# A change to a kernel

A Trainium2 kernel in raw Bass. Each change is traced through the code before it is run; then its result is given, and at the end why.

## The inputs

The reference program's inputs, by name, type and shape:

~~~text
x: float32 [64, 55, 55, 96]
L0_conv_raw_kernel: float32 [96, 25, 25]
L0_conv_bias: float32 [96]
L1_attn_w1: float32 [192, 96]
L1_attn_bn1_gamma: float32 [192]
L1_attn_bn1_beta: float32 [192]
L1_attn_bn1_mean: float32 [192]
L1_attn_bn1_var: float32 [192]
L1_attn_r: float32 [192, 192]
L1_attn_i: float32 [192, 192]
L1_attn_rb: float32 [192]
L1_attn_ib: float32 [192]
L1_attn_w2: float32 [96, 192]
L1_attn_bn2_gamma: float32 [96]
L1_attn_bn2_beta: float32 [96]
L1_attn_bn2_mean: float32 [96]
L1_attn_bn2_var: float32 [96]
L1_ffn_W1: float32 [384, 96]
L1_ffn_b1: float32 [384]
L1_ffn_W2: float32 [96, 384]
L1_ffn_b2: float32 [96]
~~~

## The kernel

This version passes the check below. Parts that the changes do not touch are left out, as marked.

~~~python
from contextlib import ExitStack
import numpy as np
import concourse.bass as bass
from concourse import mybir
ALU = mybir.AluOpType
ACT = mybir.ActivationFunctionType
F32 = mybir.dt.float32
F16 = mybir.dt.float16
F8 = mybir.dt.float8e5
B = 64
R = 55
C = 96
H = 192
HH = H // 2
F = 384
FM = F // 128
RAWK = 25
KT = 9
DIL = 3
BN_EPS = 1e-5
LN_EPS = 1e-5
GR = 6
GC = 19
GP = GR * GC
HALO = KT // 2
TROWS = 3 * GR
TW = TROWS * GC
E = 8
EC = C // E
CG = 2
NG = EC // CG
RING = 3
DEEP = 4
ITEMS = 2 * B
BLK = 3
KINDS = ((0, 18, ((1, 0, 18), (0, 0, 10), (2, 8, 18))),
         (HALO, 10, ((1, 4, 14), (0, 4, 10), (2, 8, 14))))
def conv_items(x):
    cols = [len(range(xr, R, DIL)) for xr in range(DIL)]
    v = np.zeros((2, BLK * GR, GC, C, DIL, 2, B), np.float32)
    for xr in range(DIL):
        for n in range(2):
            v[0, :, :cols[xr], :, xr, n] = x[:, n + 1::DIL, xr::DIL].transpose(1, 2, 3, 0)
            rows = x[:, 0::DIL, xr::DIL].transpose(1, 2, 3, 0)
            first = 10 * n - HALO
            lo, hi = max(0, first), min(GC, first + BLK * GR)
            v[1, lo - first:hi - first, :cols[xr], :, xr, n] = rows[lo:hi]
    v = v.reshape(2, BLK, GR, GC, C // CG, CG, DIL, ITEMS)
    return np.ascontiguousarray(v.transpose(0, 4, 2, 3, 5, 6, 1, 7)).reshape(2, C // CG, GP, CG * DIL * BLK * ITEMS)
def conv_bands(raw):
    out = np.zeros((128, C, TROWS, GC), np.float32)
    for r in range(GR):
        for xx in range(GC):
            for a in range(KT):
                for b in range(KT):
                    row, col = r - (a - HALO) + GR, xx - (b - HALO)
                    if 0 <= col < GC and (a, b) != (HALO, HALO):
                        out[r * GC + xx, :, row, col] = raw[:, DIL * a, DIL * b]
    return np.ascontiguousarray(out.reshape(128, E, EC * TW).transpose(1, 0, 2))
U = 121
S = 25
N = U * S
KH = U // 2 + 1
PAIRS_K = (KH + 1) // 2
SLOTS = PAIRS_K + 1
M = 4 * SLOTS
Q = 4 * S
NS = 8
CHUNKS = NS * B
CHUNK = (0, 4, 7, 10, 13, 16, 19, 22, 25)
MIXED = (0, 4, 8, 12, 16, 20, 24, 28, 31)
GROUP = (0, 8, 16, 24, 31)
PART = (0, 5, 10, 15, 20, 25)
JC = 4
KC = 8
TOK = JC * U
AR = 3
XR = 3
OR = 3
SCALE = -2
TURN = -1
GATE = 10
JOIN = 12
MIX = 14
INV = 15
ROWS = 29
RES = 30
NORM = 39
TURN2 = 40
UP = 41
DOWN = 42
FIRST = -9
LAST = CHUNKS + DOWN + 1
def tokens(n):
    return CHUNK[n % NS], CHUNK[n % NS + 1]
def pairs_of(n):
    return MIXED[n % NS], MIXED[n % NS + 1]
def halves(n):
    c0, c1 = tokens(n)
    return (c0, c0 + 2), (c0 + 2, c1)
def here(n):
    return 0 <= n < CHUNKS
def upto(n):
    return max(0, min(n, CHUNKS))
# ... lines 105 to 129 left out
def conv_stage(nc, xh, bands, cb, identity, x1):
    with ExitStack() as ctx:
        def sb(name, shape, dt=F32):
            return ctx.enter_context(nc.sbuf_tensor(name, shape, dt))
        def sem(name):
            return ctx.enter_context(nc.semaphore(name))
# ... lines 136 to 140 left out
        ps = [ctx.enter_context(nc.psum_tensor(f"cps{s}", [128, 512], F32)) for s in range(2 * DEEP)]
# ... lines 142 to 150 left out
        PASSES = 2 * E
        PER = EC * DIL
        STEP = CG * DIL
        GK = GP // 16 * 16
        LOADS = 16 * (1 + GP - GK)
        def parts(k):
            return [(n * 6, n * 6 + 6) for n in range(3)] if k == 0 else [(0, 5), (5, 10)]
        def on_dve(t, n):
            return t == PASSES - 1 and n == 1
        def image_rows(k, e, n, r0, r1):
            if k == 0:
                y0, nr = DIL * r0 + n + 1, r1 - r0
            else:
                y0, nr = DIL * (10 * n + r0), min(r1, GC - 10 * n) - r0
            return nr, slice(y0, y0 + DIL * (nr - 1) + 1, DIL)
        def biases_before(t, n):
            return sum(len(parts(u % 2)) for u in range(t)) + n + 1
        block = ctx.enter_context(nc.Block())
        @block.sync
        def _(sp):
            def load_taps(e):
                if e >= 2:
                    sp.wait_ge(lat_done, 2 * PER * (e - 1))
                sp.dma_start(toep[e % 2][:, :, :],
                             bands[e].rearrange("p (c t) -> p c t", c=EC)).then_inc(toep_in[e % 2], 16)
            def store(t, n):
                e, k = t // 2, t % 2
                r0, r1 = parts(k)[n]
                if on_dve(t, n):
                    sp.wait_ge(biased[1], 1)
                else:
                    sp.wait_ge(biased[0], biases_before(t, n))
                for h in range(2):
                    nr, ys = image_rows(k, e, h, r0, r1)
                    sp.dma_start(x1[e].rearrange("b (y x) c -> b y (x c)", y=R)[:, ys, :],
                                 xo[k][e % 2][h * B:(h + 1) * B, r0:r0 + nr, :, :]
                                 .rearrange("p r x c -> p r (x c)")).then_inc(stored[k][e % 2], 16)
            load_taps(0)
            for t in range(PASSES):
                e, k = t // 2, t % 2
                for g in range(NG):
                    n = t * NG + g
                    if n >= RING:
                        sp.wait_ge(lat_done, STEP * (n - RING + 1))
                    v = xin[n % RING][:, :, :, :, :].rearrange("p c x q i -> p (c x q i)")
                    sp.dma_start(v[0:GK, :], xh[k, e * NG + g, 0:GK]).then_inc(x_in[n % RING], 16)
                    for r in range(GK, GP):
                        sp.dma_start(v[r:r + 1, :].rearrange("p (s n) -> p s n", s=16),
                                     xh[k, e * NG + g, r:r + 1].rearrange("p (s n) -> p s n", s=16)).then_inc(x_in[n % RING], 16)
                    if k == 0 and g == 3 and e + 1 < E:
                        load_taps(e + 1)
                    if g == 1 and t >= 2 and k == 0:
                        store(t - 2, 2)
                    if g >= 4 and t:
                        store(t - 1, g - 4)
            store(PASSES - 2, 2)
            for n in range(len(parts(1))):
                store(PASSES - 1, n)
            for k in range(2):
                for s in range(2):
                    sp.wait_ge(stored[k][s], 32 * len(parts(k)) * E // 2)
        @block.scalar
        def _(act):
            act.dma_start(cbias[:, :], cb.rearrange("(a c) -> a c", a=1).broadcast_to([128, C])).then_inc(cb_in, 16)
            act.dma_start(unit[:, :], identity[0:GP, 0:GP]).then_inc(unit_in, 16)
            for t in range(PASSES):
                e, k = t // 2, t % 2
                o0, rows, _ = KINDS[k]
                if e >= 2:
                    act.wait_ge(stored[k][e % 2], 32 * len(parts(k)) * (e // 2))
                for n in range(PER):
                    m, xr = t * PER + n, n % DIL
                    cols = len(range(xr, R, DIL))
                    turned_x = ps[2 * (m % DEEP) + 1][:, o0 * GC:(o0 + rows) * GC]
                    act.wait_ge(lat_done, m + 1)
                    nc.scalar.activation(xo[k][e % 2][:, :, xr::DIL, n // DIL],
                                         turned_x.rearrange("p (r x) -> p r x", r=rows)[:, :, 0:cols],
                                         ACT.Copy).then_inc(copied, 1)
        def add_bias(engine, t, n):
            e, k = t // 2, t % 2
            r0, r1 = parts(k)[n]
            v = xo[k][e % 2][:, r0:r1, :, :].rearrange("p r x c -> p (r x) c")
            cbe = cbias[:, e * EC:(e + 1) * EC].unsqueeze(1).broadcast_to([128, (r1 - r0) * R, EC])
            return engine.tensor_tensor(v, v, cbe, ALU.add)
        @block.gpsimd
        def _(pool):
            pool.wait_ge(cb_in, 16)
            for t in range(PASSES):
                pool.wait_ge(gated, PER * (t + 1))
                for n in range(len(parts(t % 2))):
                    if not on_dve(t, n):
                        add_bias(nc.gpsimd, t, n).then_inc(biased[0], 1)
        @block.vector
        def _(dve):
            for t in range(PASSES):
                e, k = t // 2, t % 2
                rows = KINDS[k][1]
                for n in range(PER):
                    m, xr = t * PER + n, n % DIL
                    cols = len(range(xr, R, DIL))
                    lat = ps[2 * (m % DEEP)][:, 0:rows * GC].rearrange("p (r x) -> p r x", r=rows)[:, :, 0:cols]
                    v = xo[k][e % 2][:, :, xr::DIL, n // DIL]
                    dve.wait_ge(copied, m + 1)
                    nc.vector.scalar_tensor_tensor(v, lat, 1.0, v, ALU.add, ALU.mult).then_inc(gated, 1)
            dve.wait_ge(gated, PER * PASSES)
            dve.wait_ge(cb_in, 16)
            add_bias(nc.vector, PASSES - 1, 1).then_inc(biased[1], 1)
        @block.tensor
        def _(pe):
            pe.wait_ge(unit_in, 16)
            for t in range(PASSES):
                e, k = t // 2, t % 2
                o0, _, blocks = KINDS[k]
                if k == 0:
                    pe.wait_ge(toep_in[e % 2], 16 * (e // 2 + 1))
                for n in range(PER):
                    m, c, xr = t * PER + n, n // DIL, n % DIL
                    g = t * NG + c // CG
                    if n % STEP == 0:
                        pe.wait_ge(x_in[g % RING], LOADS * (g // RING + 1))
                    if m >= DEEP:
                        pe.wait_ge(gated, m - DEEP + 1)
                    for i, (q, r0, r1) in enumerate(blocks):
                        at = r0 - GR * q + GR
                        xb = xin[g % RING][0:GP, c % CG, xr, q, :]
                        last = nc.tensor.matmul(ps[2 * (m % DEEP)][:, (r0 - o0) * GC:(r1 - o0) * GC], xb,
                                                toep[e % 2][0:GP, c, at * GC:(at + r1 - r0) * GC],
                                                start=(i == 0), stop=(i == BLK - 1))
                        last = nc.tensor.transpose(ps[2 * (m % DEEP) + 1][:, q * GP:(q + 1) * GP], xb, unit[:, :])
                    last.then_inc(lat_done, 1)
def mixer_stage(nc, x1, p, a_d, g_d, out):
    with ExitStack() as ctx:
        def sb(name, shape, dt=F32):
            return ctx.enter_context(nc.sbuf_tensor(name, shape, dt))
        def sem(name):
            return ctx.enter_context(nc.semaphore(name))
        fa = sb("fa", [U, M])
        fb = sb("fb", [Q, PAIRS_K, Q])
        ib = sb("ib", [Q, PAIRS_K, Q])
        ia = sb("ia", [M, U])
        ident = sb("ident", [128, 128])
        w1t = sb("w1t", [C + 1, H])
        w2t = sb("w2t", [HH + 1, 2, C])
        rd = sb("rd", [HH, 2])
        nrd = sb("nrd", [HH, 2])
        idg = sb("idg", [HH, 2])
        rb = sb("rb", [HH, 2])
        ibias = sb("ibias", [HH, 2])
        w1q = sb("w1q", [C, F], F8)
        w2q = sb("w2q", [128, FM, C], F8)
        b1q = sb("b1q", [128, FM])
        b2q = sb("b2q", [U, C], F16)
        tok = [sb(f"tok{s}", [U, E, S, EC]) for s in range(2)]
        toks = [sb(f"toks{s}", [U, JC, C + 1]) for s in range(2)]
        xnt = [sb(f"xnt{s}", [C + 1, JC, U]) for s in range(2)]
        hid = [sb(f"hid{s}", [U, 2, H]) for s in range(2)]
        arow = [sb(f"arow{s}", [M, JC, H]) for s in range(AR)]
        acol = sb("acol", [Q, PAIRS_K, H])
        spec = sb("spec", [HH + 1, 2, PAIRS_K, Q])
        gc = [sb(f"gc{s}", [HH, KC, Q // 2]) for s in range(2)]
        gq = [sb(f"gq{s}", [HH, KC, Q // 2]) for s in range(2)]
        gv = [sb(f"gv{s}", [HH, KC, Q // 2]) for s in range(2)]
        mixed = sb("mixed", [Q, SLOTS, C])
        grow = sb("grow", [M, S, C])
        t_res = sb("t_res", [U, S, C])
        t2 = [sb(f"t2{s}", [U, S, C]) for s in range(2)]
        t8 = t_res[:, :, :].rearrange("p s c -> p (s c)").rearrange("p (e s c) -> p e s c", e=E, s=S)
        ident8 = sb("ident8", [U, U], F8)
        xn2 = [sb(f"xn2{s}", [U, JC, C], F8) for s in range(2)]
        xq = [sb(f"xq{s}", [C, TOK], F8) for s in range(XR)]
        y16 = [sb(f"y16{s}", [128, FM, TOK], F16) for s in range(2)]
        hq = [sb(f"hq{s}", [128, FM, TOK + 8], F8) for s in range(2)]
        z16 = [sb(f"z16{s}", [U, JC, C], F16) for s in range(2)]
        o_sb = [sb(f"o_sb{s}", [U, JC, C]) for s in range(OR)]
        bn = sb("bn", [U, 2 * S, 6])
        mean2 = [sb(f"mean{s}", [U, 2 * S]) for s in range(2)]
        rstd = [sb(f"rstd{s}", [U, 2 * S]) for s in range(2)]
        diff = sb("diff", [U, 2 * S])
        var = sb("var", [U, 2 * S])
        sq = sb("sq", [U, 2 * S])
        ps = ctx.enter_context(nc.psum_tensor("ps", [128, 8, 512], F32))
        with ExitStack() as wctx:
            def wsem(name):
                return wctx.enter_context(nc.semaphore(name))
            w1n = t_res[0:HH, 0:2, :]
            w2n = t_res[0:C, 2:4, :].rearrange("p a b -> p (a b)")
            stage = wctx.enter_context(nc.sbuf_tensor("stage", [128, 700], F32))
            m1 = stage[0:128, 0:FM * C].rearrange("p (m c) -> p m c", m=FM)
            b1n = stage[0:128, 288:288 + FM]
            gam1 = stage[0:HH, 292:294]
            var1 = stage[0:HH, 294:296]
            gam2 = stage[0:C, 296:297]
            var2 = stage[0:C, 297:298]
            b8 = wctx.enter_context(nc.sbuf_tensor("b8", [128, C + 4], F8))
            m2 = t_res[0:C, 4:8, :].rearrange("p a b -> p (a b)")
            b2n = t_res[0:U, 8, :]
            rows = [spec[C:C + 1, 1, 2 * n:2 * n + 2, 0:C] for n in range(4)]
            rows2 = [spec[C:C + 1, 1, 8 + n, 0:C] for n in range(4)]
            newton = [[stage[0:HH, 300 + 2 * n:302 + 2 * n] for n in range(2)],
                      [stage[0:C, 304 + n:305 + n] for n in range(2)],
                      [spec[C:C + 1, 1, 12 + 2 * n:14 + 2 * n, 0:C] for n in range(2)],
                      [spec[C:C + 1, 1, 16 + n, 0:C] for n in range(2)]]
            w_in = wsem("w_in")
            w_var = wsem("w_var")
            w_root = wsem("w_root")
            w_step = wsem("w_step")
            w_scaled = wsem("w_scaled")
            w_turned = wsem("w_turned")
            w_set = wsem("w_set")
            LOADS = 30
            block = wctx.enter_context(nc.Block())
            @block.sync
            def _(sp):
                def ld(dst, src):
                    sp.dma_start(dst, src, allow_slow_non_contiguous=True).then_inc(w_in, 16)
                ld(fa[:, :], p["c_fa"])
                ld(fb[:, :, :], p["c_fb"])
                ld(ib[:, :, :], p["c_ib"])
                ld(ia[:, :], p["c_ia"])
                ld(ident[:, :], p["c_id"])
                ld(w1n, p["w1"].rearrange("(a p) c -> p a c", a=2))
                ld(w2n, p["w2"])
                ld(m1, p["W1"].rearrange("(m p) c -> p m c", m=FM))
                ld(m2, p["W2"])
                ld(b1n, p["b1"].rearrange("(m p) -> p m", m=FM))
                ld(b2n, p["b2"].rearrange("(a c) -> a c", a=1).broadcast_to([U, C]))
                ld(gam1, p["g1"].rearrange("(a p) -> p a", a=2))
                ld(var1, p["v1"].rearrange("(a p) -> p a", a=2))
                ld(gam2, p["g2"].rearrange("(p a) -> p a", a=1))
                ld(var2, p["v2"].rearrange("(p a) -> p a", a=1))
                for n, k in enumerate(("g1", "be1", "me1", "v1")):
                    ld(rows[n], p[k].rearrange("(o a c) -> o a c", o=1, a=2))
                for n, k in enumerate(("g2", "be2", "me2", "v2")):
                    ld(rows2[n], p[k].rearrange("(o c) -> o c", o=1))
                ld(rb[:, :], p["rb"].rearrange("(a p) -> p a", a=2))
                ld(ibias[:, :], p["ib"].rearrange("(a p) -> p a", a=2))
                for dst, k in ((rd, "r"), (idg, "i")):
                    flat = p[k].rearrange("a b -> (a b)")
                    for a in range(2):
                        at = a * HH * (H + 1)
                        ld(dst[:, a:a + 1],
                           flat[at:at + (HH - 1) * (H + 1) + 1:H + 1].rearrange("(p o) -> p o", o=1))
                sp.wait_ge(w_in, 16 * (LOADS - 1))
            @block.vector
            def _(dve):
                steps = [0]
                def then(ins):
                    steps[0] += 1
                    ins.then_inc(w_step, 1)
                    dve.wait_ge(w_step, steps[0])
                dve.wait_ge(w_in, 16 * (LOADS - 1))
                last = None
                for v, n in zip((var1, var2, rows[3], rows2[3]), newton):
                    nc.vector.tensor_scalar(n[0], v, BN_EPS, None, ALU.add)
                nc.vector.tensor_scalar(nrd[:, :], rd[:, :], -1.0, None, ALU.mult).then_inc(w_var, 1)
                dve.wait_ge(w_root, 1)
                for v, n in zip((var1, var2, rows[3], rows2[3]), newton):
                    last = nc.vector.reciprocal(v, n[1])
                then(last)
                for v, n in zip((var1, var2, rows[3], rows2[3]), newton):
                    last = nc.vector.tensor_tensor(n[1], v, v, ALU.mult)
                then(last)
                for v, n in zip((var1, var2, rows[3], rows2[3]), newton):
                    last = nc.vector.tensor_tensor(n[1], n[1], n[0], ALU.mult)
                then(last)
                for v, n in zip((var1, var2, rows[3], rows2[3]), newton):
                    last = nc.vector.tensor_scalar(n[1], n[1], -0.5, 1.5, ALU.mult, ALU.add)
                then(last)
                for v, n in zip((var1, var2, rows[3], rows2[3]), newton):
                    last = nc.vector.tensor_tensor(v, v, n[1], ALU.mult)
                then(last)
                nc.vector.tensor_tensor(gam1, gam1, var1, ALU.mult)
                nc.vector.tensor_tensor(gam2, gam2, var2, ALU.mult)
                nc.vector.tensor_tensor(rows[0], rows[0], rows[3], ALU.mult)
                then(nc.vector.tensor_tensor(rows2[0], rows2[0], rows2[3], ALU.mult))
                for a in range(2):
                    nc.vector.tensor_scalar(w1n[:, a, :], w1n[:, a, :], gam1[:, a:a + 1], None, ALU.mult)
                then(nc.vector.tensor_scalar(w2n, w2n, gam2, None, ALU.mult))
                then(nc.vector.tensor_reduce(gam1, w1n, mybir.AxisListType.X, ALU.add))
                then(nc.vector.tensor_scalar(gam1, gam1, 1.0 / C, None, ALU.mult))
                for a in range(2):
                    last = nc.vector.tensor_scalar(w1n[:, a, :], w1n[:, a, :], gam1[:, a:a + 1], None,
                                                   ALU.subtract)
                last.then_inc(w_scaled, 1)
                nc.vector.tensor_tensor(rows[2], rows[2], rows[0], ALU.mult)
                then(nc.vector.tensor_tensor(rows2[2], rows2[2], rows2[0], ALU.mult))
                nc.vector.tensor_tensor(w1t[C:C + 1, :].rearrange("p (a c) -> p a c", a=2),
                                        rows[1], rows[2], ALU.subtract)
                then(nc.vector.tensor_tensor(rows2[1], rows2[1], rows2[2], ALU.subtract))
                nc.vector.tensor_scalar(w2t[C:C + 1, 0, :], rows2[1], 2.0 * R, None, ALU.mult)
                nc.vector.tensor_copy(b8[:, 0:FM], b1n, saturate=False)
                then(nc.vector.tensor_copy(b8[0:U, 4:4 + C], b2n, saturate=False))
                nc.vector.tensor_copy(b1q[:, :], b8[:, 0:FM])
                then(nc.vector.tensor_copy(b2q[:, :], b8[0:U, 4:4 + C]))
                dve.wait_ge(w_turned, 1)
                nc.vector.tensor_copy(w1t[0:C, :], ps[0:C, 0, 0:H])
                nc.vector.tensor_copy(w2t[0:HH, :, :].rearrange("p a c -> p (a c)"), ps[0:HH, 1, 0:2 * C])
                nc.vector.tensor_copy(w1q[:, :], ps[0:C, 2, 0:F], saturate=False)
                nc.vector.tensor_copy(w2q[:, :, :].rearrange("p m c -> p (m c)"), ps[:, 3, 0:FM * C],
                                      saturate=False)
                nc.vector.tensor_copy(ident8[:, :], ident[0:U, 0:U], saturate=False)
                nc.vector.memset(mixed[:, PAIRS_K, :], 0.0)
                for v in toks:
                    nc.vector.memset(v[:, :, C:C + 1], 1.0)
                for v in y16:
                    nc.vector.memset(v[:, :, :], 0.0)
                for v in hq:
                    nc.vector.memset(v[:, :, :], 0.0)
                then(nc.vector.memset(spec[HH:HH + 1, :, :, :], 0.0))
                nc.vector.memset(spec[HH:HH + 1, 0, 0, 0:1], 1.0)
            @block.scalar
            def _(act):
                act.wait_ge(w_var, 1)
                for n in newton:
                    last = nc.scalar.activation(n[1], n[0], ACT.Sqrt)
                last.then_inc(w_root, 1)
            @block.tensor
            def _(pe):
                pe.wait_ge(w_in, 16 * (LOADS - 1))
                pe.wait_ge(w_scaled, 1)
                for a in range(2):
                    nc.tensor.transpose(ps[0:C, 0, a * HH:(a + 1) * HH], w1n[:, a, :], ident[0:HH, 0:HH])
                    nc.tensor.transpose(ps[0:HH, 1, a * C:(a + 1) * C], w2n[:, a * HH:(a + 1) * HH],
                                        ident[0:C, 0:C])
                for m in range(FM):
                    nc.tensor.transpose(ps[0:C, 2, m * 128:(m + 1) * 128], m1[:, m, :], ident[:, :])
                    last = nc.tensor.transpose(ps[:, 3, m * C:(m + 1) * C], m2[:, m * 128:(m + 1) * 128],
                                               ident[0:C, 0:C])
                last.then_inc(w_turned, 1)
        tok_in = [sem(f"tok_in{s}") for s in range(2)]
        tok_scaled = sem("tok_scaled")
        turned = sem("turned")
        xnt_ready = sem("xnt_ready")
        w1_done = sem("w1_done")
        hid_ready = sem("hid_ready")
        a_done = sem("a_done")
        a_ready = [sem(f"a_ready{h}") for h in range(2)]
        a_stored = [sem(f"a_stored{s}") for s in range(AR)]
        acol_in = [sem(f"acol_in{q}") for q in range(4)]
        x_done = sem("x_done")
        c_ready = sem("c_ready")
        m_ready = sem("m_ready")
        v_ready = sem("v_ready")
        v_cut = sem("v_cut")
        s_ready = sem("s_ready")
        d_ready = sem("d_ready")
        w2_done = sem("w2_done")
        w2_ready = sem("w2_ready")
        i_done = sem("i_done")
        g_ready = sem("g_ready")
        g_stored = [sem(f"g_stored{q}") for q in range(4)]
        grow_in = [sem(f"grow_in{h}") for h in range(2)]
        res_in = [sem(f"res_in{h}") for h in range(2)]
        ia_done = sem("ia_done")
        t2_ready = sem("t2_ready")
        xn2_ready = sem("xn2_ready")
        turned2 = sem("turned2")
        xq_ready = sem("xq_ready")
        f1_done = sem("f1_done")
        y16_ready = sem("y16_ready")
        relu_ready = sem("relu_ready")
        hq_ready = sem("hq_ready")
        f2_done = sem("f2_done")
        z_ready = sem("z_ready")
        z_biased = sem("z_biased")
        o_ready = sem("o_ready")
        o_stored = [sem(f"o_stored{s}") for s in range(OR)]
        root_ready = sem("root_ready")
        scale_ready = sem("scale_ready")
        ln_step = sem("ln_step")
        tok_stats = sem("tok_stats")
        t2_stats = sem("t2_stats")
        x1s = x1.rearrange("e b (u s) c -> b u e s c", u=U)
        outs = out.rearrange("b y x c -> b (y x) c").rearrange("b (u s) c -> b u s c", u=U)
        COL = ps[0:HH, 0:2, :].rearrange("p n (k t) -> p (n k) t", t=128)
        TURNED, WIDE, ROW, MIXP, INVP, DOWNP = 2, 3, 4, 5, 6, 7
        def group(t):
            q = t % NS // 2
            return GROUP[q], GROUP[q + 1], GROUP[q + 1] - GROUP[q], t % 2
        def mixed_before(t):
            return max(0, (t // NS - 1) * NS + t % NS // 2 * 2 + 2)
        def rounds(k):
            return 0 if k < B else S, 2 * S if 0 <= k - 5 < B else S
        def uses(n, s, r):
            return len(range(s, n + 1, r))
        LN_STEPS = 9
        SLOTS_G = range(FIRST, LAST + 1)
        block = ctx.enter_context(nc.Block())
        @block.sync
        def _(sp):
            def store_rows(n):
                i, (c0, c1) = n // NS, tokens(n)
                for h in range(2):
                    sp.wait_ge(a_ready[h], n + 1)
                sp.dma_start(a_d[i, c0:c1, :, :].rearrange("s m h -> m s h"),
                             arow[n % AR][:, 0:c1 - c0, :]).then_inc(a_stored[n % AR], 16)
            def load_columns(i, q):
                for s in range(AR):
                    sp.wait_ge(a_stored[s], 16 * uses(i * NS + NS - 1, s, AR))
                if i:
                    sp.wait_ge(x_done, (i - 1) * NS + 2 * q + 2)
                src = a_d[i].rearrange("s (r p) h -> (s r) p h", p=SLOTS)
                sp.dma_start(acol[:, GROUP[q]:GROUP[q + 1], :],
                             src[:, GROUP[q]:GROUP[q + 1], :]).then_inc(acol_in[q], 16)
            def store_mixed(n):
                i, q = n // NS, n % NS // 2
                sp.wait_ge(g_ready, n + 1)
                p0, p1 = GROUP[q], GROUP[q + 1] if q < 3 else SLOTS
                sp.dma_start(g_d[i].rearrange("s (r p) c -> (s r) p c", p=SLOTS)[:, p0:p1, :],
                             mixed[:, p0:p1, :]).then_inc(g_stored[q], 16)
            def load_back(i, h):
                c0, c1 = CHUNK[4 * h], CHUNK[4 * h + 4]
                for q in range(4):
                    sp.wait_ge(g_stored[q], 16 * (i + 1))
                if i:
                    sp.wait_ge(ia_done, (i - 1) * NS + 4 * h + 4)
                for m0 in (0, M // 2):
                    sp.dma_start(grow[m0:m0 + M // 2, c0:c1, :],
                                 g_d[i, c0:c1].rearrange("s m c -> m s c")[m0:m0 + M // 2]).then_inc(grow_in[h], 16)
                if i:
                    sp.wait_ge(t2_ready, (i - 1) * NS + 4 * h + 4)
                sp.dma_start(t8[:, :, c0:c1, :].rearrange("p e s c -> p e (s c)"),
                             x1s[i, :, :, c0:c1, :].rearrange("u e s c -> u e (s c)")).then_inc(res_in[h], 16)
            def load_tokens(k):
                if k >= 2:
                    sp.wait_ge(tok_scaled, (k - 1) * NS)
                sp.dma_start(tok[k % 2][:, :, :, :].rearrange("p e s c -> p e (s c)"),
                             x1s[k].rearrange("u e s c -> u e (s c)")).then_inc(tok_in[k % 2], 16)
            def store_out(n):
                i, (c0, c1) = n // NS, tokens(n)
                sp.wait_ge(o_ready, n + 1)
                sp.dma_start(outs[i, :, c0:c1, :], o_sb[n % OR][:, 0:c1 - c0, :]).then_inc(o_stored[n % OR], 16)
            for g in SLOTS_G:
                if g % NS == 7 and 0 <= g // NS + 2 < B:
                    load_tokens(g // NS + 2)
                if here(g - 1):
                    store_rows(g - 1)
                if g % NS == 0 and 0 <= g // NS - 1 < B:
# ... lines 589 to 603 left out
        def _(pool):
            b2 = b2q[:, :].unsqueeze(1).broadcast_to([U, JC, C])
            def cut_value(t):
                pool.wait_ge(v_ready, t + 1)
                v = gv[t % 2][:, 0:group(t)[2], :]
                nc.gpsimd.tensor_scalar(v, v, 0.0, None, ALU.max).then_inc(v_cut, 1)
            def add_sum(t):
                p0, p1, n, hf = group(t)
                sv = spec[0:HH, hf, p0:p1, 0:Q // 2]
                pool.wait_ge(m_ready, t + 1)
                nc.gpsimd.tensor_tensor(sv, sv, gc[t % 2][:, 0:n, :], ALU.add).then_inc(s_ready, 1)
            def finish(n):
                c0, c1 = tokens(n)
                z = z16[n % 2][:, 0:c1 - c0, :]
                pool.wait_ge(z_ready, n + 1)
                nc.gpsimd.tensor_tensor(z, z, b2[:, 0:c1 - c0, :], ALU.add).then_inc(z_biased, 1)
                pool.wait_ge(z_biased, n + 1)
                if n >= OR:
                    pool.wait_ge(o_stored[n % OR], 16 * (n // OR))
                nc.gpsimd.tensor_tensor(o_sb[n % OR][:, 0:c1 - c0, :], t2[n // NS % 2][:, c0:c1, :], z,
                                        ALU.add).then_inc(o_ready, 1)
            def scale(n):
                k, (c0, c1) = n // NS, tokens(n)
                pool.wait_ge(scale_ready, k + 1)
                if n >= 2:
                    pool.wait_ge(turned, n - 1)
                v = toks[n % 2][:, 0:c1 - c0, 0:C].rearrange("p j (e c) -> p j e c", e=E)
                r = rstd[k % 2][:, c0:c1].unsqueeze(2).unsqueeze(3).broadcast_to([U, c1 - c0, E, EC])
                nc.gpsimd.tensor_tensor(v, tok[k % 2][:, :, c0:c1, :].rearrange("p e j c -> p j e c"), r,
                                        ALU.mult).then_inc(tok_scaled, 1)
            for g in SLOTS_G:
                if here(g - NORM):
                    pool.wait_ge(xn2_ready, g - NORM + 1)
                if here(g - GATE - 1):
                    cut_value(g - GATE - 1)
                    add_sum(g - GATE - 1)
                if here(g - SCALE):
                    scale(g - SCALE)
                if here(g - DOWN):
                    finish(g - DOWN)
        @block.scalar
        def _(act):
            def out_turn2(n):
                w = tokens(n)[1] - tokens(n)[0]
                act.wait_ge(turned2, n + 1)
                if n >= XR:
                    act.wait_ge(f1_done, n - XR + 1)
                nc.scalar.activation(xq[n % XR][:, 0:w * U].rearrange("p (j t) -> p j t", t=U),
                                     ps[0:C, TURNED, :].rearrange("p (j t) -> p j t", j=JC)[:, 0:w, 0:U],
                                     ACT.Copy, saturate=False).then_inc(xq_ready, 1)
            def gate_value(t):
                n, hf = group(t)[2:]
                act.wait_ge(x_done, t + 1)
                if t >= 2:
                    act.wait_ge(v_ready, t - 1)
                nc.scalar.activation(gq[t % 2][:, 0:n, :], COL[:, 0:n, 0:Q // 2], ACT.Identity,
                                     bias=ibias[:, hf:hf + 1], scale=idg[:, hf:hf + 1])
# ... lines 661 to 673 left out
            def relu(n, part):
                s0, s1 = halves(n)[part]
                act.wait_ge(w1_done, 2 * n + part + 1)
                if n:
                    act.wait_ge(a_done, 2 * n - 1 + part)
                nc.scalar.activation(hid[part][:, 0:s1 - s0, :].rearrange("p j h -> p (j h)"),
                                     ps[0:U, WIDE, 0:(s1 - s0) * H], ACT.Relu).then_inc(hid_ready, 1)
            def out_mix(n):
                p0, p1 = pairs_of(n)
                act.wait_ge(w2_done, n + 1)
                if n >= NS:
                    act.wait_ge(g_stored[n % NS // 2], 16 * (n // NS))
                nc.scalar.activation(mixed[:, p0:p1, :].rearrange("p k c -> p (k c)"),
                                     ps[0:Q, MIXP, 0:(p1 - p0) * C], ACT.Copy).then_inc(w2_ready, 1)
            def out_inverse(n):
                p0, p1 = pairs_of(n)
                act.wait_ge(i_done, n + 1)
                nc.scalar.activation(mixed[:, p0:p1, :].rearrange("p k c -> p (k c)"),
                                     ps[0:Q, INVP, 0:(p1 - p0) * C], ACT.Copy).then_inc(g_ready, 1)
            def out_down(n):
                w = tokens(n)[1] - tokens(n)[0]
                act.wait_ge(f2_done, n + 1)
                if n >= 2:
                    act.wait_ge(o_ready, n - 1)
                nc.scalar.activation(z16[n % 2][:, 0:w, :].rearrange("p j c -> p (j c)"),
                                     ps[0:U, DOWNP, 0:w * C], ACT.Copy).then_inc(z_ready, 1)
            def out_turn(n):
                w = tokens(n)[1] - tokens(n)[0]
                act.wait_ge(turned, n + 1)
                if n >= 2:
                    act.wait_ge(w1_done, 2 * n - 2)
                nc.scalar.activation(xnt[n % 2][:, 0:w, :],
                                     ps[0:C + 1, TURNED, :].rearrange("p (j t) -> p j t", j=JC)[:, 0:w, 0:U],
                                     ACT.Copy).then_inc(xnt_ready, 1)
            def out_up(n):
                w = (tokens(n)[1] - tokens(n)[0]) * U
                act.wait_ge(f1_done, n + 1)
                if n >= 2:
                    act.wait_ge(hq_ready, n - 1)
                nc.scalar.activation(y16[n % 2][:, :, 0:w], ps[:, MIXP:MIXP + FM, 0:w],
                                     ACT.Copy).then_inc(y16_ready, 1)
            def root(k):
                r0, r1 = rounds(k)
                act.wait_ge(ln_step, k * LN_STEPS + 4)
                nc.scalar.activation(rstd[k % 2][:, r0:r1], sq[:, r0:r1], ACT.Sqrt).then_inc(root_ready, 1)
            def rows_out(n, part):
                s0, s1 = halves(n)[part]
                c0 = tokens(n)[0]
                act.wait_ge(a_done, 2 * n + part + 1)
                if part == 0 and n >= AR:
                    act.wait_ge(a_stored[n % AR], 16 * (n // AR))
                nc.scalar.activation(arow[n % AR][:, s0 - c0:s1 - c0, :].rearrange("p j h -> p (j h)"),
                                     ps[0:M, ROW, 0:(s1 - s0) * H], ACT.Copy).then_inc(a_ready[part], 1)
# ... lines 727 to 742 left out
                    rows_out(g, 0)
                if here(g - INV):
                    out_inverse(g - INV)
                if here(g - DOWN):
                    out_down(g - DOWN)
                if here(g - TURN):
                    out_turn(g - TURN)
                if here(g):
                    relu(g, 1)
                if here(g - UP):
                    out_up(g - UP)
        @block.vector
        def _(dve):
            def then(ins, k, n):
                ins.then_inc(ln_step, 1)
                dve.wait_ge(ln_step, k * LN_STEPS + n)
            def variance(k):
                r0, r1 = rounds(k)
                v = bn[:, r0:r1, :]
                mean, d, w, q = (x[:, r0:r1] for x in (mean2[k % 2], diff, var, sq))
                dve.wait_ge(tok_stats, (len(PART) - 1) * min(k + 1, B))
                if k >= 5:
                    dve.wait_ge(t2_stats, NS * (k - 4))
                nc.vector.tensor_tensor(mean, v[:, :, 1], v[:, :, 4], ALU.add)
                nc.vector.tensor_tensor(d, v[:, :, 1], v[:, :, 4], ALU.subtract)
                then(nc.vector.tensor_tensor(w, v[:, :, 2], v[:, :, 5], ALU.add), k, 1)
                nc.vector.tensor_scalar(mean, mean, 0.5, None, ALU.mult)
                then(nc.vector.scalar_tensor_tensor(q, d, C / 4.0, d, ALU.mult, ALU.mult), k, 2)
                then(nc.vector.tensor_tensor(w, w, q, ALU.add), k, 3)
                then(nc.vector.tensor_scalar(q, w, 1.0 / C, LN_EPS, ALU.mult, ALU.add), k, 4)
            def inverse_root(k):
                r0, r1 = rounds(k)
                r, d, w, q = (x[:, r0:r1] for x in (rstd[k % 2], diff, var, sq))
                dve.wait_ge(root_ready, k + 1)
                then(nc.vector.reciprocal(d, r), k, 5)
                then(nc.vector.tensor_tensor(w, d, d, ALU.mult), k, 6)
                then(nc.vector.tensor_tensor(w, w, q, ALU.mult), k, 7)
                then(nc.vector.tensor_scalar(w, w, -0.5, 1.5, ALU.mult, ALU.add), k, 8)
                then(nc.vector.tensor_tensor(r, d, w, ALU.mult), k, 9)
                dve.sem_inc(scale_ready, 1)
            def widen_bias(n):
                w = (tokens(n)[1] - tokens(n)[0]) * U
                w += w % 2
                y, q = y16[n % 2], hq[n % 2]
                dve.wait_ge(y16_ready, n + 1)
                for m in range(FM):
                    last = nc.vector.tensor_scalar(y[:, m, 0:w], y[:, m, 0:w], b1q[:, m:m + 1], 0.0,
                                                   ALU.add, ALU.max)
                last.then_inc(relu_ready, 1)
                if n >= 2:
                    dve.wait_ge(f2_done, n - 1)
                dve.wait_ge(relu_ready, n + 1)
                nc.vector.tensor_copy(q[:, :, 0:w], y[:, :, 0:w], saturate=False).then_inc(hq_ready, 1)
            def join(t):
                p0, p1, n, hf = group(t)
                dv = spec[0:HH, hf, p0:p1, Q // 2:Q]
                dve.wait_ge(v_cut, t + 1)
                nc.vector.scalar_tensor_tensor(dv, dv, 0.0, gv[t % 2][:, 0:n, :],
                                               ALU.max, ALU.subtract).then_inc(d_ready, 1)
            def value(t):
                p0, p1, n, hf = group(t)
                xi = COL[:, 0:n, Q // 2:Q]
                dv = spec[0:HH, hf, p0:p1, Q // 2:Q]
                dve.wait_ge(c_ready, t + 1)
                if mixed_before(t):
                    dve.wait_ge(w2_done, mixed_before(t))
                nc.vector.scalar_tensor_tensor(dv, xi, rd[:, hf:hf + 1], gq[t % 2][:, 0:n, :], ALU.mult, ALU.add)
                if t >= 2:
                    dve.wait_ge(d_ready, t - 1)
                nc.vector.scalar_tensor_tensor(gv[t % 2][:, 0:n, :], xi, nrd[:, hf:hf + 1], gq[t % 2][:, 0:n, :],
                                               ALU.mult, ALU.add).then_inc(v_ready, 1)
            def larger(t):
                p0, p1, n, hf = group(t)
                sv = spec[0:HH, hf, p0:p1, 0:Q // 2]
                dve.wait_ge(c_ready, t + 1)
                nc.vector.tensor_tensor(sv, COL[:, 0:n, 0:Q // 2], sv, ALU.max).then_inc(m_ready, 1)
            def normalise(n):
                i, (c0, c1) = n // NS, tokens(n)
                k = (i + 5) % 2
                if n >= 2:
                    dve.wait_ge(turned2, n - 1)
                for j in range(c0, c1):
                    last = nc.vector.tensor_scalar(xn2[n % 2][:, j - c0, :], t2[i % 2][:, j, :],
                                                   mean2[k][:, S + j:S + j + 1], rstd[k][:, S + j:S + j + 1],
                                                   ALU.subtract, ALU.mult, saturate=False)
                last.then_inc(xn2_ready, 1)
            def token_stats(k, n):
                dve.wait_ge(tok_in[k % 2], 16 * (k // 2 + 1))
                for j in range(PART[n], PART[n + 1]):
                    last = nc.vector.bn_stats(bn[:, j, :], tok[k % 2][:, :, j, :])
                last.then_inc(tok_stats, 1)
            def result_stats(n):
                c0, c1 = tokens(n)
                dve.wait_ge(t2_ready, n + 1)
                for j in range(c0, c1):
                    last = nc.vector.bn_stats(bn[:, S + j, :], t2[n // NS % 2][:, j, :])
                last.then_inc(t2_stats, 1)
            def residual(n):
                i, (c0, c1) = n // NS, tokens(n)
                dve.wait_ge(ia_done, n + 1)
                dve.wait_ge(res_in[n % NS // 4], 16 * (i + 1))
                if i >= 2:
                    dve.wait_ge(o_ready, n - 2 * NS + 1)
                nc.vector.tensor_tensor(t2[i % 2][:, c0:c1, :].rearrange("p j (e c) -> p j e c", e=E),
                                        ps[0:U, ROW, 0:(c1 - c0) * C].rearrange("p (j e c) -> p j e c", e=E, c=EC),
                                        t8[:, :, c0:c1, :].rearrange("p e j c -> p j e c"),
                                        ALU.add).then_inc(t2_ready, 1)
            for g in SLOTS_G:
                k, c = (g + 2) // NS, g % NS
                if c == 6 and 0 <= k < B + 5:
                    variance(k)
                if here(g - RES):
                    residual(g - RES)
                if 1 <= c <= 5 and 0 <= g // NS + 1 < B:
                    token_stats(g // NS + 1, c - 1)
                if here(g - RES):
                    result_stats(g - RES)
                if here(g - DOWN):
                    widen_bias(g - DOWN)
                if here(g - JOIN):
                    join(g - JOIN)
                if here(g - NORM):
                    normalise(g - NORM)
                if here(g - GATE):
                    value(g - GATE)
                    larger(g - GATE)
                if c == 6 and 0 <= k < B + 5:
                    inverse_root(k)
        @block.tensor
        def _(pe):
            def columns(t):
                p0, _, n, hf = group(t)
                pe.wait_ge(acol_in[t % NS // 2], 16 * (t // NS + 1))
                if t:
                    pe.wait_ge(v_ready, t)
                    pe.wait_ge(m_ready, t)
                for p in range(n):
                    last = nc.tensor.matmul(COL[:, p, 0:Q], acol[:, p0 + p, hf * HH:(hf + 1) * HH],
                                            fb[:, p0 + p, :], start=True, stop=True)
                last.then_inc(x_done, 1)
            def widen(n, part):
                s0, s1 = halves(n)[part]
                c0 = tokens(n)[0]
                if part == 0:
                    pe.wait_ge(xnt_ready, n + 1)
                if n or part:
                    pe.wait_ge(hid_ready, 2 * n + part)
                for j in range(s1 - s0):
                    last = nc.tensor.matmul(ps[0:U, WIDE, j * H:(j + 1) * H], xnt[n % 2][:, s0 - c0 + j, :],
                                            w1t[:, :], start=True, stop=True)
                last.then_inc(w1_done, 1)
            def rows(n, part):
                s0, s1 = halves(n)[part]
                pe.wait_ge(hid_ready, 2 * n + part + 1)
                if part:
                    pe.wait_ge(a_ready[0], n + 1)
                    if upto(n - ROWS + 1):
                        pe.wait_ge(t2_ready, upto(n - ROWS + 1))
                elif n:
                    pe.wait_ge(a_ready[1], n)
                nc.tensor.matmul(ps[0:M, ROW, 0:(s1 - s0) * H], fa[:, :],
                                 hid[part][:, 0:s1 - s0, :].rearrange("p j h -> p (j h)"),
                                 start=True, stop=True).then_inc(a_done, 1)
            def mix(n):
                p0, p1 = pairs_of(n)
                tiles = n // NS * NS + n % NS // 2 * 2 + 2
                pe.wait_ge(s_ready, tiles)
                pe.wait_ge(d_ready, tiles)
                if n:
                    pe.wait_ge(w2_ready, n)
                if upto(n + MIX - UP):
                    pe.wait_ge(y16_ready, upto(n + MIX - UP))
                for p in range(p0, p1):
                    o = ps[0:Q, MIXP, (p - p0) * C:(p - p0 + 1) * C]
                    nc.tensor.matmul(o, spec[0:HH + 1, 0, p, :], w2t[0:HH + 1, 0, :], start=True, stop=False)
                    last = nc.tensor.matmul(o, spec[0:HH, 1, p, :], w2t[0:HH, 1, :], start=False, stop=True)
                last.then_inc(w2_done, 1)
            def inverse(n):
                p0, p1 = pairs_of(n)
                pe.wait_ge(w2_ready, n + 1)
                if n:
                    pe.wait_ge(g_ready, n)
                if upto(n + INV - UP):
                    pe.wait_ge(y16_ready, upto(n + INV - UP))
                for p in range(p0, p1):
                    last = nc.tensor.matmul(ps[0:Q, INVP, (p - p0) * C:(p - p0 + 1) * C], ib[:, p, :],
                                            mixed[:, p, :], start=True, stop=True)
                last.then_inc(i_done, 1)
            def down(n):
                w = tokens(n)[1] - tokens(n)[0]
                pe.wait_ge(hq_ready, n + 1)
                pe.wait_ge(y16_ready, n + 1)
                if n:
                    pe.wait_ge(z_ready, n)
                for j in range(w):
                    for m in range(FM):
                        last = nc.tensor.matmul(ps[:, DOWNP, C * j:C * (j + 1)],
                                                hq[n % 2][:, m, j * U:j * U + 128], w2q[:, m, :],
                                                start=(m == 0), stop=(m == FM - 1))
                last.then_inc(f2_done, 1)
            def turn(n):
                c0, c1 = tokens(n)
                pe.wait_ge(tok_scaled, n + 1)
                if n:
                    pe.wait_ge(xnt_ready, n)
                if upto(n + TURN - TURN2):
                    pe.wait_ge(xq_ready, upto(n + TURN - TURN2))
                for j in range(c0, c1):
                    last = nc.tensor.transpose(ps[0:C + 1, TURNED, 128 * (j - c0):128 * (j - c0) + U],
                                               toks[n % 2][:, j - c0, :], ident[0:U, 0:U])
                last.then_inc(turned, 1)
            def up(n):
                w = (tokens(n)[1] - tokens(n)[0]) * U
                pe.wait_ge(xq_ready, n + 1)
                pe.wait_ge(w2_ready, upto(n + UP - MIX + 1))
                pe.wait_ge(g_ready, upto(n + UP - INV + 1))
                if n:
                    pe.wait_ge(z_ready, n)
                    pe.wait_ge(y16_ready, n)
                for m in range(FM):
                    last = nc.tensor.matmul(ps[:, MIXP + m, 0:w], w1q[:, m * 128:(m + 1) * 128],
                                            xq[n % XR][:, 0:w], start=True, stop=True)
                last.then_inc(f1_done, 1)
            def inverse_rows(n):
                c0, c1 = tokens(n)
                pe.wait_ge(grow_in[n % NS // 4], 32 * (n // NS + 1))
                pe.wait_ge(a_ready[0], min(n + ROWS + 1, CHUNKS))
                pe.wait_ge(a_ready[1], min(n + ROWS, CHUNKS))
                if n:
                    pe.wait_ge(t2_ready, n)
                nc.tensor.matmul(ps[0:U, ROW, 0:(c1 - c0) * C], ia[:, :],
                                 grow[:, c0:c1, :].rearrange("p j c -> p (j c)"),
                                 start=True, stop=True).then_inc(ia_done, 1)
            def turn2(n):
                c0, c1 = tokens(n)
                pe.wait_ge(xn2_ready, n + 1)
                pe.wait_ge(xnt_ready, upto(n + TURN2 - TURN + 1))
                if n:
                    pe.wait_ge(xq_ready, n)
                for j in range(c1 - c0):
                    last = nc.tensor.matmul(ps[0:C, TURNED, 128 * j:128 * j + U], xn2[n % 2][:, j, :],
                                            ident8[:, :], start=True, stop=True)
                last.then_inc(turned2, 1)
            for g in SLOTS_G:
# ... lines 987 to 1010 left out
_INS = {
# ... lines 1012 to 1017 left out
def build(nc, p, out):
    x1 = nc.dram_tensor("x1_d", [E, B, R * R, EC], F32).ap()
    a_d = nc.dram_tensor("a_d", [B, S, M, H], F32).ap()
    g_d = nc.dram_tensor("g_d", [B, S, M, C], F32).ap()
    conv_stage(nc, p["items"], p["bands"], p["cb"], p["c_id"], x1)
    mixer_stage(nc, x1, p, a_d, g_d, out)
def kernel(**inputs):
    import concourse.bacc as _bacc
    from concourse.bass_utils import run_bass_kernel_spmd as _run
    nc = _bacc.Bacc("TRN2", target_bir_lowering=False, num_devices=1, dynamic_dma_scratch_size=1024)
    arrays, p = {}, {}
    for name, a in (("items", conv_items(np.asarray(inputs["x"]))), ("bands", conv_bands(np.asarray(inputs["L0_conv_raw_kernel"])))):
        arrays[f"in_{name}"] = a
        p[name] = nc.dram_tensor(f"in_{name}", a.shape, F32, kind="ExternalInput").ap()
    for name, short in _INS.items():
        a = np.ascontiguousarray(inputs[name])
        arrays[f"in_{name}"] = a
        p[short] = nc.dram_tensor(f"in_{name}", a.shape, mybir.dt.from_np(a.dtype), kind="ExternalInput").ap()
    for name, a in transform_constants().items():
        arrays[f"in_{name}"] = a
        p[name] = nc.dram_tensor(f"in_{name}", a.shape, F32, kind="ExternalInput").ap()
    out = nc.dram_tensor("out_0", (B, R, R, C), F32, kind="ExternalOutput").ap()
# ... lines 1040 to 1043 left out
~~~

## The check

Each version is built for the chip and then run in the instruction-level simulator with its race detector on. The run must end, and the outputs must be finite and agree with the reference within bounds. A version can fail by a data race, a semaphore race, a deadlock, NaN or inf, wrong values, a read of memory that it has not written, or a refusal by the build. The simulator fills memory that was never written with NaN and refuses most reads of bytes that still belong to an earlier tile. The race detector takes semaphore waits and drains, with what follows from them, as order. Queue order serves between TensorE's matmuls and transposes, except in the row-tile case below; on another engine it does not order a compute instruction's write after an earlier compute instruction's read, whatever the distance. It also counts as data races, when nothing orders them, two engines on one PSUM bank and 32-partition quadrant, reads included; two matmuls from different row tiles of one tiling mode into one bank and quadrant; and two Pool instructions in which different Q7 cores both read or both write the same 16 partitions, the cores being counted from each operand's start partition. A wait on an engine's compute instruction covers its earlier compute instructions. Most reads of SBUF or PSUM bytes last written under another tensor's name are refused, padding included.

## Change 1, to the kernel above

~~~diff
--- before.py
+++ after.py
@@ -357,6 +357,7 @@
             w_scaled = wsem("w_scaled")
             w_turned = wsem("w_turned")
             w_set = wsem("w_set")
+            w_clear = wsem("w_clear")
             LOADS = 30
             block = wctx.enter_context(nc.Block())
             @block.sync
@@ -398,6 +399,7 @@
                     steps[0] += 1
                     ins.then_inc(w_step, 1)
                     dve.wait_ge(w_step, steps[0])
+                nc.vector.memset(stage[:, FM * C + 16:FM * C + 64], 0.0).then_inc(w_clear, 1)
                 dve.wait_ge(w_in, 16 * (LOADS - 1))
                 last = None
                 for v, n in zip((var1, var2, rows[3], rows2[3]), newton):
@@ -445,7 +447,8 @@
                 dve.wait_ge(w_turned, 1)
                 nc.vector.tensor_copy(w1t[0:C, :], ps[0:C, 0, 0:H])
                 nc.vector.tensor_copy(w2t[0:HH, :, :].rearrange("p a c -> p (a c)"), ps[0:HH, 1, 0:2 * C])
-                nc.vector.tensor_copy(w1q[:, :], ps[0:C, 2, 0:F], saturate=False)
+                nc.vector.tensor_copy(w1q[:, :].rearrange("p (m r t) -> p r m t", m=FM, r=2),
+                                      ps[0:C, 4:6, 0:64 * FM].rearrange("p r (m t) -> p r m t", m=FM), saturate=False)
                 nc.vector.tensor_copy(w2q[:, :, :].rearrange("p m c -> p (m c)"), ps[:, 3, 0:FM * C],
                                       saturate=False)
                 nc.vector.tensor_copy(ident8[:, :], ident[0:U, 0:U], saturate=False)
@@ -473,9 +476,15 @@
                     nc.tensor.transpose(ps[0:HH, 1, a * C:(a + 1) * C], w2n[:, a * HH:(a + 1) * HH],
                                         ident[0:C, 0:C])
                 for m in range(FM):
-                    nc.tensor.transpose(ps[0:C, 2, m * 128:(m + 1) * 128], m1[:, m, :], ident[:, :])
                     last = nc.tensor.transpose(ps[:, 3, m * C:(m + 1) * C], m2[:, m * 128:(m + 1) * 128],
                                                ident[0:C, 0:C])
+                for m in range(FM):
+                    for r in range(2):
+                        for h in range(2):
+                            last = nc.tensor.matmul(ps[64 * h:64 * h + 64, 4 + r, 64 * m:64 * m + 64],
+                                                    stage[64 * r:64 * r + 64, C * m + 64 * h:C * m + 64 * h + 64],
+                                                    ident[64 * r:64 * r + 64, 64 * r:64 * r + 64],
+                                                    start=True, stop=True)
                 last.then_inc(w_turned, 1)
         tok_in = [sem(f"tok_in{s}") for s in range(2)]
         tok_scaled = sem("tok_scaled")
@@ -849,10 +858,10 @@
                                         ALU.add).then_inc(t2_ready, 1)
             for g in SLOTS_G:
                 k, c = (g + 2) // NS, g % NS
+                if here(g - RES):
+                    residual(g - RES)
                 if c == 6 and 0 <= k < B + 5:
                     variance(k)
-                if here(g - RES):
-                    residual(g - RES)
                 if 1 <= c <= 5 and 0 <= g // NS + 1 < B:
                     token_stats(g // NS + 1, c - 1)
                 if here(g - RES):
~~~

### Trace

1. The diff, hunk by hunk.
 - H1 adds the semaphore `w_clear`.
 - H2 adds a DVE memset of `stage[:, 304:352]` (FM*C = 288) on 128 partitions, incrementing `w_clear`, ahead of the `w_in` wait.
 - H3 makes the `w1q` copy read PSUM banks 4 and 5, 192 columns each, in place of bank 2.
 - H4 drops the three W1 transposes into bank 2. It adds 12 matmuls (m 0..2, r 0..1, h 0..1) reading 64-row blocks of `stage` and `ident`, writing banks 4 and 5. `w_turned` is on the last one.
 - H5 moves `residual` ahead of `variance` in each DVE slot.

2. H1: who waits on `w_clear`? No printed line does. It is an increment with no reader, so it cannot block anything, and no wait can be met by the wrong increment.

3. H2: which bytes does the memset share with others? The DMA loads into `stage` are `m1` at 0:288, `b1n` at 288:291, `gam1` at 292:294, `var1` at 294:296, `gam2` at 296:297 and `var2` at 297:298. None reaches 304. The `newton` columns are 300:304 for list 0 and 304, 305 for list 1, all on partitions 0..95. Columns 304 and 305 therefore overlap.
 - Column 305 is written by ScalarE (`activation(n[1], n[0], ACT.Sqrt)`) after `act.wait_ge(w_var, 1)`. That increment is on a later DVE instruction, and a wait on it covers the memset.
 - Column 304 is written by the DVE `tensor_scalar(n[0], v, BN_EPS, ...)`. Only the `w_in` wait lies between, and the memset does not feed it. This is a write after a write on one engine, with no wait on the memset. The check says outright that queue order does not order a write after an earlier read off TensorE; it does not name this pair as plainly. The kernel itself uses `then(...)` between its two memsets of `spec[HH:HH+1]`. A possible race stays open here.

4. H3: does the copy address the right values? `w1q` viewed as (m r t) puts column 128m + 64r + t at [r, m, t]. The source is bank 4+r, column 64m+t. For m=1, r=1, t=5, destination 197 reads bank 5 column 69. The matmul for r takes W1 rows 64r.. of block m, so bank 5 column 69 is row 69 of block 1, which is 197. The mapping agrees. The output is fp8 in SBUF and the source is one fp32 PSUM tensor, both legal for VectorE.

5. H4, order and banks. `m1` comes from `w_in` and `ident` likewise; PE waits for `16 * (LOADS - 1)`.
 - LOADS is 30, so the wait is for 464. Counting: 15 loads through `var2`, 8 rows, `rb` and `ibias`, 4 diagonals, total 29. That agrees with 29*16.
 - Row tile r=0 writes only bank 4 and r=1 only bank 5, so two row tiles never share a bank. The h=0 and h=1 outputs start at partitions 0 and 64, different quadrants.
 - Each matmul is a complete group. A later `start=True` in the same bank clears bits and not data, as the Trainium skill's PSUM page states, so the columns of m=0 survive m=1 and m=2.
 - The DVE copies follow `dve.wait_ge(w_turned, 1)`. That increment is on the last matmul, which covers the earlier ones.

6. H4, operand extents. The stationary columns are C*m + 64h to C*m + 64h + 64.
 - m=0, h=0: 0:64. m=0, h=1: 64:128, whose last 32 columns belong to m=1. They are loaded data and land on partitions 96..127, which the copy (0:C) does not take.
 - m=1, h=1: 160:224, again loaded data.
 - m=2, h=1: 192+64 = 256 to 320. Columns 256:288 are W1. Columns 288:320 lie past `m1`.
 The slice is inside the 700-column tensor, so bounds hold.

7. Who has written 288:320 under the name `stage` before that read? The r=0 block covers partitions 0..63.
 - 288:291: `b1n`, written. 291: no line writes it; `b1n` stops at 288+FM = 291 and `gam1` begins at 292.
 - 292:298: loaded. 298 and 299: no line writes them; `var2` ends at 298 and `newton` begins at 300.
 - 300:306: `newton` plus the memset. 306:320: the memset.
 For r=1, partitions 64..127, the gap is larger. `gam1`, `var1`, `gam2`, `var2` and `newton` list 0 cover only partitions 0..95, so partitions 96..127 are unwritten over 291:304.
 Could the memset close it? It begins at FM*C + 16 = 304, beyond every gap. Could another alias close it? `w1n`, `w2n`, `m2` and `b2n` are on `t_res`, and `rows` is on `spec`. If conv tensors once held these bytes, the read is of bytes last written under another name, also refused.
 The matmul at m=2, r=0, h=1 therefore reads unwritten bytes on every schedule.

8. Does the spill reach a result? Stationary columns 288:320 map to output partitions 96..127, while the copy takes 0:96. `w1q` would be finite and correct, but the operand read itself is at fault, before any value is compared.

9. H4, races on the same read. The newton and gamma columns are last written by DVE before the instruction that raises `w_scaled`, on which PE waits. Later DVE instructions only read `b1n`. No new race there.

10. H5: can `residual` ahead of `variance` close a cycle? At slot g, `residual(g-30)` waits `ia_done` g-29. `inverse_rows(g-30)` needs `a_ready[0]` of g and `a_ready[1]` of g-1, which are row outputs through chunks g-1 and g-2, and not chunk g. The root fed by this slot's `variance` comes later than those. The exact PE and ACT slot order is partly left out, but nothing printed ties `ia_done` to this `variance`.
 Data: `variance` touches `bn`, `mean2`, `diff`, `var`, `sq`; `residual` writes `t2`. The reuse of `t2` is held by `dve.wait_ge(o_ready, n - 2 * NS + 1)`. At g=46 (c=6), n=16 waits for `o_ready` 1, chunk 0 of two images back. `result_stats` still follows `residual`.

11. Weighing. The moved `residual`, the bank split and the copy layout hold. Column 304 carries a possible same-engine write-write race, less surely counted. The read of columns 291, 298 and 299, and of partitions 96..127 across 291:304, is certain on every schedule, because the memset starts too late to cover them. The forecast is a refused read of unwritten memory at the m=2, h=1 matmul, with the column 304 race as the rival.

Verdict before the run: it reads memory that it has not written, or goes out of bounds (chance of passing: 5 in 100).

### Result

The version failed with a data race.

~~~text
RaceCondition: Single-core race (core 0)
WRITE(stage) without proper synchronization with prior op WRITE(stage) which is DVE instruction #578, but this WRITE is only synchronized with DVE instructions through #577.
Prior Instruction I-7140 : DVE Memset out=[dt.float32@stage_set+304:[[700, 128], [1, 48]]] mode=Const constant=0  update:S[w_clear]++1
Current Instruction I-7143 : DVE TensorScalarPtr out=[dt.float32@stage_set+304:[[700, 96], [1, 1]]] in=[dt.float32@stage_set+297:[[700, 96], [1, 1]], 0.00001] op0=AluOpType.add reverse0=False op1=AluOpType.bypass reverse1=False apply_transpose=False is_tensor_scalar_addr=False is_scalar_tensor_tensor=False is_tensor_tensor_scan=False negate_second_output=False 
~~~

## Trying a fix

Step 4 found it: I-7140, the memset, and I-7143, `tensor_scalar` adding 0.00001 to `var2`, both write column 304 unordered. Start the memset at 288, which also fills step 7's gaps; `b1n` and later loads wait for `w_clear`, so DVE's `w_in` wait orders 304 too.

~~~diff
--- before.py
+++ after.py
@@ -374,4 +374,5 @@
                 ld(m1, p["W1"].rearrange("(m p) c -> p m c", m=FM))
                 ld(m2, p["W2"])
+                sp.wait_ge(w_clear, 1)
                 ld(b1n, p["b1"].rearrange("(m p) -> p m", m=FM))
                 ld(b2n, p["b2"].rearrange("(a c) -> a c", a=1).broadcast_to([U, C]))
@@ -400,5 +401,5 @@
                     ins.then_inc(w_step, 1)
                     dve.wait_ge(w_step, steps[0])
-                nc.vector.memset(stage[:, FM * C + 16:FM * C + 64], 0.0).then_inc(w_clear, 1)
+                nc.vector.memset(stage[:, FM * C:FM * C + 64], 0.0).then_inc(w_clear, 1)
                 dve.wait_ge(w_in, 16 * (LOADS - 1))
                 last = None
~~~

The chain memset, `w_clear`, later loads, `w_in` now precedes every DVE write to the columns, and `w_var` carries it to ScalarE. Columns 288:320 are written on all 128 partitions before the matmuls read them. The memset waits for nothing, so the new wait cannot block, and `w_in` still totals 464. The residual risk is a hidden fault in the 64-row matmuls or the moved `residual`; both look sound, so passing is likely. Chance of passing: 85 in 100.

The patched version passed the check.

The run confirms the patch: the write race on column 304 is gone, and the 64-row matmuls and the moved `residual` pass with it; the patched version was not run on a chip. It cures the fault. The text of the fix credits step 4, but the pair stands in step 3; step 4 is about the layout of the `w1q` copy. The new start at 288, which step 7 calls for, was not run alone. Given up is some overlap: loads from `b1n` on wait for the memset, those into other tensors included. A DVE wait on `w_clear` right after the memset would also order column 304, but it would not order the loads into 288:298, which the new start overlaps; it was not run.

## Why change 1 failed

The deciding rule comes from the message: of two writes to one column by DVE, the later must be synchronized with the earlier, and queue order does not supply that. In the original kernel the `newton` write had no memset before it to meet.

Harm on a chip is unclear. If the memset's zero landed last, `var2 + BN_EPS` would be lost. The Vector page of the Trainium skill says the DRAIN is no visibility fence, but its measurements are reads after writes.

The trace in hindsight. Step 3 found the exact pair and left it open: "A possible race stays open here." It took the lack of a stated rule for two same-engine writes as doubt. The check takes semaphore waits and drains as order and grants queue order only to TensorE. The kernel's own `then(...)` between its overlapping memsets of `spec` pointed the same way.

Step 11 then ranked the race below the unwritten read as "less surely counted". Both followed from the code, and the race comes first: the `tensor_scalar` on column 304 precedes the DVE instruction that raises `w_scaled`, which PE needs before any of these matmuls.

Step 7's arithmetic holds: the m=2, h=1 slice 256:320 includes columns 291, 298 and 299, which no printed line of the failing version writes. That refusal was not run, as the race stopped the version first. The patched version lacks the gap, since its memset starts at 288. The count of 29 loads in step 5 also holds.

To carry over. When a write such as a memset is added over part of a shared scratch tensor, compare its bytes with every alias of that tensor, and require that a wait or a drain, directly or through a chain of waits, orders it before a later read or write of common bytes, even on the same Vector queue. With two certain faults, rank them by which instruction must run first.
